# A change to a kernel

A Trainium2 kernel in raw Bass. Each change is traced through the code before it is run; then its result is given, and at the end why.

## The inputs

The reference program's inputs, by name, type and shape:

~~~text
x: float32 [16, 128, 256]
ctx_1024: float32 [16, 128, 256]
mask_1x1xSxS2_ik0: int32 [1, 1, 128, 128]
mask_BxS2_bk0: bool [16, 128]
L0_xattn_wq_w: float32 [256, 256]
L0_xattn_wq_b: float32 [256]
L0_xattn_wk_w: float32 [256, 256]
L0_xattn_wk_b: float32 [256]
L0_xattn_wv_w: float32 [256, 256]
L0_xattn_wv_b: float32 [256]
L0_xattn_out_w: float32 [256, 256]
L0_xattn_out_b: float32 [256]
L0_ffn_w_gate: float32 [8, 256]
L0_ffn_w1: float32 [8, 256, 128]
L0_ffn_w2: float32 [8, 128, 256]
L0_ffn_w3: float32 [8, 256, 128]
L0_ffn_sw1: float32 [256, 256]
L0_ffn_sw2: float32 [256, 256]
L0_ffn_sw3: float32 [256, 256]
L0_ffn_expert_bias: float32 [8]
L1_ffn_router_kernel_DE: float32 [256, 8]
L1_ffn_kernel_gating_EDF: float32 [8, 256, 512]
L1_ffn_kernel_up_EDF: float32 [8, 256, 512]
L1_ffn_kernel_down_EFD: float32 [8, 512, 256]
L2_xattn_Wq: float32 [256, 256]
L2_xattn_bq: float32 [256]
L2_xattn_Wk: float32 [256, 256]
L2_xattn_bk: float32 [256]
L2_xattn_Wv: float32 [256, 256]
L2_xattn_bv: float32 [256]
L2_xattn_Wo: float32 [256, 256]
L2_xattn_bo: float32 [256]
L2_ffn_kernel: float32 [256, 256]
L2_ffn_bias: float32 [256]
L2_ffn_a: float32 [256, 16]
L2_ffn_b: float32 [16, 256]
L3_xattn_Wk1: float32 [256, 256]
L3_xattn_Wq1: float32 [256, 256]
L3_xattn_Wv1: float32 [256, 256]
L3_xattn_Wk2: float32 [256, 256]
L3_xattn_Wq2: float32 [256, 256]
L3_xattn_Wv2: float32 [256, 256]
L3_xattn_W1: float32 [256, 256]
L3_xattn_b1: float32 [256]
L3_xattn_W2: float32 [256, 256]
L3_xattn_b2: float32 [256]
L3_xattn_gamma: float32 [256]
L3_xattn_beta: float32 [256]
L3_ffn_gate_w: float32 [8, 256]
L3_ffn_w1: float32 [8, 1024, 256]
L3_ffn_w2: float32 [8, 256, 1024]
L3_ffn_w3: float32 [8, 1024, 256]
~~~

## The kernel

This version passes the check below. Parts that the changes do not touch are left out, as marked.

~~~python
from contextlib import ExitStack
import concourse.bass as bass
from concourse import mybir
P = 128
TILES = 16
T = 4
GROUPS = TILES // T
STREAMS = 2
TS = T // STREAMS
FIRST = TILES - T
D = 256
KC = D // P
H = 16
HD = D // H
E = 8
NTOK = TILES * P
CAP = NTOK
SLOT = 128
REGION = CAP // SLOT
MOE_TILES = 2 * NTOK // SLOT + E - 1
SPARE = E * REGION
EARLY = 16
LOOPS = {1: (MOE_TILES - EARLY) // 2, 3: MOE_TILES // 2}
ROW = D + 4
# ... lines 25 to 28 left out
HIDS = {1: 512, 3: 1024}
PAIRBLK = [4 * (b + 1) for b in range(4)]
# ... lines 31 to 38 left out
AX = mybir.AxisListType.X
RMAX = bass.bass_isa.ReduceOp.max
ds = bass.ds
# ... lines 42 to 47 left out
UNIT_RING = {"s": SCORE_RING, "p": PROB_RING, "o": PROB_RING}
# ... lines 49 to 57 stand in the diff
        self.ring = 0
# ... lines 59 to 77 left out
        plan = {key: (b, base, per[b], k) for key, (b, base, k) in table.items()}
# ... lines 79 to 81 left out
def job(plan, key, turn):
    b, base, per, k = plan[key]
    return b, turn * per + (base + k + 1)
class Waits:
    def __init__(self, engine):
        self.engine = engine
        self.plan = self.turn = None
    def at_least(self, sem, plan, key, turn, more):
        b, n = job(plan, key, turn)
        _, base, _, k = plan[key]
# ... lines 92 to 99 left out
LATE = range(1, T)
LAST_SHIFT = 1
END = "end"
STEPS = {"phase1": 142,  "moe3": 14, "last": 16}
def build(nc, ins, out):
    x_in, ctx_in, mask_qk, mask_bk = ins["x"], ins["ctx"], ins["mask_qk"], ins["mask_bk"]
# ... lines 106 to 133 left out
    l1_keys = [("xT3", 0), ("xT3", 1), ("lg1",), ("rk",)]
    k1.remove(("lg",))
    at, mid = k1.index(("xT1", 0)), k1.index(("up", 2))
# ... lines 137 to 139 left out
    jf = bp.phase(k1f, GROUPS - 1)
# ... lines 141 to 147 stand in the diff
    def moe_steps(h, kind):
# ... lines 149 to 207 left out
    with ctx:
        def sb(name, shape, dt=F32):
            return ctx.enter_context(nc.sbuf_tensor(name, shape, dt))
        sems = {}
        def sem(name):
            if name not in sems:
                sems[name] = ctx.enter_context(nc.semaphore(name))
            return sems[name]
        bank = [ctx.enter_context(nc.psum_tensor(f"bank{b}", [P, 512], F32)) for b in range(8)]
        bank_full = [sem(f"bank_full{b}") for b in range(8)]
        bank_empty = [sem(f"bank_empty{b}") for b in range(8)]
        xs_dram = nc.dram_tensor("expert_rows_in", ((SPARE + 1) * SLOT, D), F32, kind="Internal").ap()
        xs3_dram = nc.dram_tensor("expert_rows_in3", ((SPARE + 1) * SLOT, ROW), F32, kind="Internal").ap()
        ys_dram = nc.dram_tensor("expert_rows_out", ((SPARE + 1) * SLOT, D), F32, kind="Internal").ap()
        X = sb("x_stream", [P, TILES * D])
        ident = sb("ident", [P, P])
        identb = sb("ident_bf16", [P, P], BF16)
        tri = sb("tri", [P, P], BF16)
        ones = sb("ones", [P, P], BF16)
        neg_half = sb("neg_half", [P, T])
        lower8 = sb("lower8", [P, E, E])
        lower4 = sb("lower4", [P, 4, 4])
        head_of = sb("head_of_row", [P, 8])
        region0 = sb("region_start", [P, E])
# ... lines 232 to 240 left out
        Wr = {1: sb("w_router1", [P, KC, E]), 3: sb("w_router3", [P, KC, E])}
        IDX = sb("slot_index", [P, TILES * 2], U32)
        IDXG = sb("slot_index_group", [P, T * 2], U32)
# ... lines 244 to 246 left out
        WREG = sb("weights", [P, 9984])
        BIG = sb("work", [P, 12288])
        KB, SB = 3, 4
# ... lines 250 to 254 left out
        CG = sb("ctx_rows", [P, T, D])
        CG2 = sb("ctx_rows_layer1", [P, T, D])
        CG2D = sb("ctx_rows_by_dim", [P, T, D])
        NA = sb("norm_rows_layer1", [P, T, D])
# ... lines 259 to 263 left out
        kT = sb("k_cols", [P, KC, T * P])
        qT = sb("q_cols", [P, KC, T * P])
        XN = sb("norm_rows", [P, T, D])
        xT = sb("norm_cols", [P, KC, T * P])
# ... lines 268 to 272 left out
        PRD = [PRDA[:, :], SPAN[:, 8:16, :].rearrange("p h k -> p (h k)")]
# ... lines 274 to 279 left out
        ST = sb("stats", [P, T, 6])
        MV = sb("mean_var", [P, T, 2])
        VE = sb("var_eps", [P, T])
        RS = sb("rstd", [P, T])
        MX = sb("row_max", [P, 64])
        RC = sb("row_rec", [P, 64])
        MX16 = sb("row_max16", [P, T * H])
        RC16 = sb("row_rec16", [P, T * H])
        small = sb("small", [P, 16, T * E])
        cmpa = sb("cmpa", [P, T * E * E])
        cmpb = sb("cmpb", [P, T * E * E])
# ... lines 291 to 293 left out
        RANK = sb("rank", [P, T, E])
        OH = sb("onehot", [P, T, 2, E])
        OHT = sb("onehot_t", [P, T, 2, E])
        SEL = sb("selected", [P, T, E], BF16)
        base = sb("list_len", [P, E])
# ... lines 299 to 308 left out
        INFO = sb("slot_info", [P, 2, 6])
# ... lines 310 to 337 left out
        NX = V0[:, :, :, :].rearrange("p t h n -> p (t h n)")[:, 640:640 + T * ROW].rearrange("p (t n) -> p t n", t=T)
# ... lines 339 to 390 left out
        def per_tile(ps, n=D):
# ... lines 392 to 406 left out
        xg = lambda g, t: X[:, ds((T * g + t) * D, D)]
        xgroup = lambda g: X[:, ds(g * T * D, T * D)].rearrange("p (t n) -> p t n", t=T)
        def bc(ap, n):
            return ap.unsqueeze(len(ap.shape)).to_broadcast(list(ap.shape) + [n])
        def rep(ap, n, at=1):
            s = list(ap.shape)
            return ap.unsqueeze(at).to_broadcast(s[:at] + [n] + s[at:])
# ... lines 414 to 421 left out
        w3loads = [(W3[n], ins["w3" + n]) for n in L3N] + [(KER, ins["kernel"]), (WVV[:, :, 0:D], ins["w3v3"])]
# ... lines 423 to 437 left out
        def _(sp):
# ... lines 439 to 443 left out
            sp.dma_start(CG[:, :, :], ctx_in[0:T, :, :].rearrange("t p n -> p t n")).then_inc(sem("ctx_loaded"), 16)
# ... lines 445 to 460 left out
                sp.dma_start(CG[:, :, :], ctx_in[T:2 * T, :, :].rearrange("t p n -> p t n")).then_inc(sem("ctx_loaded"), 16)
# ... lines 462 to 469 left out
                    sp.dma_start(CG[:, :, :], ctx_in[ds((g + 1) * T, T), :, :].rearrange("t p n -> p t n")).then_inc(sem("ctx_loaded"), 16)
# ... lines 471 to 481 left out
            def experts(layer):
# ... lines 483 to 540 left out
                def early_tiles():
# ... lines 542 to 560 left out
                    for j in range(-1, EARLY - 2):
# ... lines 562 to 566 left out
                        if j >= 0:
# ... lines 568 to 575 stand in the diff
                    filled(jg, 0, ("acc", "ey", EARLY - 2))
# ... lines 577 to 604 left out
                    pair(loop, n, n + 1, True, True)
# ... lines 606 to 617 stand in the diff
            def next_ctx(plan, turn, g):
                b, n = job(plan, ("cT", 1), turn)
                sp.wait_ge(bank_full[b], n + 1)
                sp.dma_start(CG[:, :, :], ctx_in[g * T:(g + 1) * T, :, :].rearrange("t p n -> p t n")).then_inc(sem("ctx_loaded"), 16)
# ... lines 622 to 644 left out
        def _(pe):
            empties = Waits(pe)
            def fill(plan, g, key):
                b = empties.at_least(bank_empty, plan, key, g, 0)
                return bank[b], b
            def ready(plan, g, key):
# ... lines 651 to 660 stand in the diff
# ... lines 661 to 673 left out
            def rows1(plan, g, name, w, src):
                for t in range(T):
                    ps, b = fill(plan, g, (name, t))
# ... lines 677 to 703 stand in the diff
                ready(plan, turn, ("cT", 0))
                ready(plan, turn, ("cT", 1))
                cols(plan, turn, "kT", W0["k"], cT)
                rows1(plan, turn, "v", W0["v"], cT)
                pe.wait_ge(sem("normed"), 2 * g + 1)
# ... lines 709 to 715 left out
                for a, i in att_order:
                    t, j, u, w = i // 2, i % 2, i % KB, i % SB
                    if a == "s":
# ... lines 719 to 721 left out
                        for m in range(KC):
                            for x in range(2):
                                rows = slice(32 * (2 * j + x), 32 * (2 * j + x) + 32)
# ... lines 725 to 761 left out
                pe.wait_ge(sem("normed"), 2 * g + 2)
# ... lines 763 to 852 left out
            def early_tiles(where):
                for j in EARLY_AT[where]:
                    if j + 1 < EARLY:
                        early_up(j + 1)
                    early_down(j)
# ... lines 858 to 934 left out
            def phase3(plan, turn, g, following, prev=None, before=None):
# ... lines 936 to 987 left out
                def router_logits():
                    for u in streams:
                        ready(plan, turn, ("xT7", u))
                    logits(plan, turn, "lg1", Wr[3], kT)
                streams = range(STREAMS)
# ... lines 993 to 999 stand in the diff
                    turned("cT", u, CG)
# ... lines 1001 to 1067 left out
                probs3(0)
# ... lines 1069 to 1075 stand in the diff
                query4(1)
# ... lines 1077 to 1114 left out
            early_tiles("opening")
            routed_start()
            early_tiles("counted")
            for g in range(GROUPS):
                routed(g)
# ... lines 1120 to 1129 stand in the diff
                pe.wait_ge(sem("rows_loaded0"), 16 * ((EARLY // 2 if layer == 1 else LOOPS[3] + 1) + 1))
                turned_rows(first, 0, 0, XS if layer == 1 else XS3)
                experts(layer, 0, "start", 0, first, 0)
# ... lines 1133 to 1148 left out
        def _(act):
            fulls = Waits(act)
            def full(plan, g, key):
                b = fulls.at_least(bank_full, plan, key, g, 1)
                return bank[b], b
            def copy_cols(plan, g, name, dst, bias=None):
                for m in range(KC):
                    ps, b = full(plan, g, (name, m))
                    if bias is None:
                        act.activation(dst[:, m, :], ps[:, :], ACT.Copy).then_inc(bank_empty[b], 1)
                    else:
                        act.activation(dst[:, m, :], ps[:, :], ACT.Identity, bias=col_bias[:, bias, m:m + 1]).then_inc(bank_empty[b], 1)
            def phase1(plan, turn, g, prev):
# ... lines 1162 to 1208 left out
                act.activation(LGA[:, ds(g * T * E, T * E)], ps[:, 0:T * E], ACT.Copy).then_inc(bank_empty[b], 1)
            def router0_exp():
                act.wait_ge(sem("router0_in"), 1)
                act.activation(R0(0), R0(0), ACT.Exp).then_inc(sem("logits_exp"), 1)
            def routed(g):
                ps, b = full(jg, 0, ("ow", g))
                act.activation(OWT, ps[:, :].rearrange("p (t n) -> p t n", t=T), ACT.Copy).then_inc(bank_empty[b], 1)
# ... lines 1216 to 1226 stand in the diff
                u = j % 2
                ps, b = full(jg, 0, ("acc", "ey", j))
                act.wait_ge(sem(f"y_stored{u}"), 16 * (j // 2 + PRIMED))
                act.activation(YS[:, u, :], ps[:, 0:D], ACT.Copy).then_inc(bank_empty[b], 1)
            def early_tiles(where, part=slice(None)):
                for j in EARLY_AT[where][part]:
                    if j + 1 < EARLY:
                        early_silu(j + 1)
                    early_result(j)
            def exps16(count, part=range(T)):
# ... lines 1237 to 1248 stand in the diff
            def experts(layer, i, kind, turn):
# ... lines 1250 to 1278 left out
            def phase3(plan, turn, g, following, prev=None, body=True):
# ... lines 1280 to 1332 left out
                for u in streams:
                    copy("xT5", u, cols_of(xT, u))
                for u in streams:
# ... lines 1336 to 1348 stand in the diff
                copy("q4", 0, cols_of(aT, 0))
# ... lines 1350 to 1367 left out
            early_silu(0)
            early_tiles("opening")
# ... lines 1370 to 1386 stand in the diff
                with act.Fori(0, LOOPS[layer] - 1) as n:
                    experts(layer, n + 1, "loop", n)
                experts(layer, LOOPS[layer], "end", 0)
# ... lines 1390 to 1393 left out
            phase3(j3, 0, 1, 2, 0)
# ... lines 1395 to 1401 stand in the diff
            step = [0, 0, 0]
            turn_of = [0]
            def d(ins):
                ins.then_inc(sem("dve_step"), 1)
                step[2] += 1
                return ins
# ... lines 1408 to 1418 left out
            def full(plan, g, key):
                b = fulls.at_least(bank_full, plan, key, g, 1)
                return bank[b], b
            def evacuated(plan, g, key):
                empties.at_least(bank_empty, plan, key, g, 1)
            def tt(o, a, b, op):
                return dve.tensor_tensor(o, a, b, op)
            def norm_stats(src, eps, which=range(T), stream="", ST=ST, MV=MV, VE=VE):
                lo, hi = which[0], which[-1] + 1
                for t in which:
                    d(dve.bn_stats(ST[:, t, :], src(t)))
                settle()
                alone()
                for t in which:
                    d(dve.bn_aggr(MV[:, t, :], ST[:, t, :]))
                settle()
                dve.tensor_scalar(VE[:, lo:hi], MV[:, lo:hi, 1], eps, None, ALU.add).then_inc(sem("variance" + stream), 1)
            def norm_apply(src, dst, count, last=None, which=range(T), stream=""):
                dve.wait_ge(sem("rstd" + stream), count)
                for t in which:
                    i = dve.tensor_scalar(dst(t), src(t), MV[:, t, 0:1], RS[:, t:t + 1], ALU.subtract, ALU.mult)
                    if t < which[-1] or last is None:
                        d(i)
                    else:
                        i.then_inc(sem(last + stream), 1)
# ... lines 1444 to 1564 left out
            def early_gates(j):
                u = j % 2
                for s in range(HIDS[1] // P // 2):
                    ps, b = full(jg, 0, ("eu", j, s))
                    dve.wait_ge(sem("silu_slots"), HIDS[1] // P // 2 * j + (s + 1))
                    tt(HTE[:, u, 2 * s:2 * s + 2, :], ps[:, 256:512].rearrange("p (c n) -> p c n", c=2),
                       SGE[:, b, :].rearrange("p (c n) -> p c n", c=2), ALU.mult).then_inc(bank_empty[b], 1)
# ... lines 1572 to 1636 left out
            def layer1_pieces(g, powers, shifts, part=range(T)):
# ... lines 1638 to 1687 left out
                pieces += [scale, largest, shift, "shifted", total, inverse]
                for t in part:
# ... lines 1690 to 1703 stand in the diff
                    self.left = list(pieces)
                def some(self, count):
                    for _ in range(count):
                        while self.left and isinstance(self.left[0], str):
                            self.left.pop(0)
                        if self.left:
                            self.left.pop(0)()
                def until(self, mark):
                    while mark in self.left:
# ... lines 1713 to 1820 stand in the diff
# ... lines 1821 to 1974 left out
            def phase3(plan, turn, g, following, prev=None, before=None):
# ... lines 1976 to 2038 left out
                if before is None:
# ... lines 2040 to 2043 left out
# ... lines 2044 to 2051 stand in the diff
                settle()
# ... lines 2053 to 2135 left out
            def last_lists(turn):
                logits_out(j3l, 0)
                lists(j3l, 0, GROUPS - 1, turn, False)
# ... lines 2139 to 2198 left out
            def straight(body):
                step[1] = 0
                body()
                step[0], step[2] = step[0] + step[2], 0
# ... lines 2203 to 2207 left out
            def last_rows():
                last = GROUPS - 1
                late = Pieces(layer1_pieces(last, 2 * last + 1, GROUPS, LATE))
                routed_start(late.some)
                for g in range(GROUPS):
                    routed_pairs(g)
                    late.some(4)
                    for t in range(T):
                        routed_gate(g, t)
# ... lines 2217 to 2223 stand in the diff
                        late.some(5 if j == EARLY_AT[2][0] else 0)
                late.some(6)
                routed_end()
                for j in EARLY_AT["rest"]:
# ... lines 2228 to 2244 stand in the diff
                plan_tiles(False)
                early_gates(j[1])
# ... lines 2247 to 2251 left out
            dve.wait_ge(sem("w3_loaded"), 16 * len(w3loads))
            straight(quantized_weight)
            straight(folded_bias)
            straight(lambda: phase3(j3f, 0, 0, None))
            straight(lambda: phase3(j3a, 0, 0, 1, None, (j3f, 0)))
# ... lines 2257 to 2263 stand in the diff
        def _(pool):
            def alone():
                pool.sem_inc(sem("pool_passed"), 1)
            def power(count, stream=""):
                pool.wait_ge(sem("variance" + stream), count)
                pool.tensor_tensor(RS[:, :], VE[:, :], neg_half[:, :], ALU.pow).then_inc(sem("rstd" + stream), 1)
            def powers(count):
                for u in range(STREAMS):
                    part = slice(u * TS, (u + 1) * TS)
                    pool.wait_ge(sem(f"variance_s{u}"), count)
                    pool.tensor_tensor(RS[:, part], VE[:, part], neg_half[:, part], ALU.pow).then_inc(sem(f"rstd_s{u}"), 1)
            def x_bias(g):
                pool.wait_ge(sem("normed"), 2 * g + 1)
                alone()
                xx = xgroup(g)
                pool.tensor_tensor(xx, xx, rep(row_bias[:, BO0, :], T), ALU.add).then_inc(sem("x_biased"), 1)
            def x_bias_streams(g, name, count, which):
                for u in range(STREAMS):
# ... lines 2282 to 2284 left out
                    pool.tensor_tensor(xx, xx, rep(row_bias[:, which, :], TS), ALU.add).then_inc(sem(f"x_biased_s{u}"), 1)
# ... lines 2286 to 2295 stand in the diff
            def gather(g, turn, u=0):
                pool.tensor_copy(IDXP[:, u, :], IDX[:, ds(g * 2 * T, 2 * T)]).then_inc(sem("gather_index"), 1)
# ... lines 2298 to 2303 left out
            def phase1(plan, turn, g, prev, sent=None):
# ... lines 2305 to 2310 left out
                if prev is not None:
                    power(2 * prev + 2, "_l1")
                power(2 * g + 2)
# ... lines 2314 to 2320 stand in the diff
                powers(6 * g + 2)
# ... lines 2322 to 2325 left out
                for u in range(STREAMS):
# ... lines 2327 to 2330 left out
                    pool.tensor_tensor(n1, n1, rep(row_bias[:, BET, :], TS), ALU.add).then_inc(sem(f"n1_ready_s{u}"), 1)
                powers(6 * g + 4)
                for u in range(STREAMS):
                    pool.wait_ge(sem(f"normed_s{u}"), 3 * g + 3)
                    pool.tensor_tensor(tiles(N2B, u), tiles(N2, u), rep(row_bias[:, BB2, :], TS), ALU.add).then_inc(sem(f"n2_biased_s{u}"), 1)
# ... lines 2336 to 2342 stand in the diff
                if following is not None:
# ... lines 2344 to 2398 left out
            pool.affine_select(out=head_of[:, :], in_=head_of[:, :], pattern=[[HD, 8]], compare_op=ALU.is_ge, fill=0.0,
                               base=HD - 1, channel_multiplier=-1).then_inc(sem("masks_built"), 1)
# ... lines 2401 to 2410 left out
            pool.partition_all_reduce(MX[:, 2:3], MX[:, 1:2], P, RMAX).then_inc(sem("absmax_all"), 1)
# ... lines 2412 to 2415 left out
            query_power(0)
# ... lines 2417 to 2423 stand in the diff
                alone()
# ... lines 2425 to 2428 left out
            start, loop, end = (moe[3][kind][1] for kind in ("start", "loop", "end"))
# ... lines 2430 to 2437 left out
def kernel(**inputs):
# ... lines 2439 to 2469 left out
        gu = np.concatenate([gate, up], axis=2).reshape(E, KC, P, 2 * hid).transpose(0, 2, 1, 3).reshape(E, P, -1)
        dn = down.reshape(E, hid // P, P, D).transpose(0, 2, 1, 3).reshape(E, P, -1)
# ... lines 2472 to 2477 left out
    ins = {n: nc.dram_tensor(f"in_{n}", a.shape, mybir.dt.from_np(a.dtype), kind="ExternalInput").ap() for n, a in arrays.items()}
# ... lines 2479 to 2482 left out
~~~

## The check

Each version is built for the chip and then run in the instruction-level simulator with its race detector on. The run must end, and the outputs must be finite and agree with the reference within bounds. A version can fail by a data race, a semaphore race, a deadlock, NaN or inf, wrong values, a read of memory that it has not written, or a refusal by the build. The simulator fills memory that was never written with NaN and refuses most reads of bytes that still belong to an earlier tile.

## Change 1, to the kernel above

~~~diff
--- before.py
+++ after.py
@@ -49,9 +49,10 @@
 EARLY_RING = [0, 1, 2, 3]
 ROUTED_RING = [4, 5]
 GAP_RING = {"ex": EARLY_RING, "eu": EARLY_RING}
-GAP_RING.update({name: ROUTED_RING for name in ("cnt", "gt", "ow", "gu", "hs", "dn", "xT3", "lg1", "rk")})
-EARLY_AT = {"opening": [0, 1], "counted": [2], 0: [3], 1: [4], 2: [5, 6], 3: [7], "rest": [8, 9], "first": [10, 11],
-            "logits": [12], "lists": [13, 14, 15]}
+GAP_RING.update({name: ROUTED_RING for name in ("cnt", "gt", "ow", "gu", "hs", "dn")})
+GAP_RING.update({name + part: ROUTED_RING for name in ("xT3", "lg1", "rk") for part in "ab"})
+EARLY_AT = {"opening": [0, 1], "counted": [2], 0: [3], 1: [4], 2: [5, 6], 3: [7], "rest": [8, 9], "logits": [10],
+            "ranks": [11, 12], "lists": [13, 14, 15]}
 class BankPlan:
     def __init__(self):
         self.done = [0] * 8
@@ -141,7 +142,9 @@
     gap_keys = [("cnt",), ("gt",)]
     for g in range(GROUPS):
         gap_keys += [("ow", g)] + [("gu", g, t) for t in range(T)] + [("hs", g)]
-    gap_keys += [("dn",)] + l1_keys
+    gap_keys += [("dn",)]
+    for part in "ab":
+        gap_keys += [("xT3" + part, 0), ("xT3" + part, 1), ("lg1" + part,), ("rk" + part,)]
     for j in range(EARLY):
         gap_keys += [("ex", j)] + [("eu", j, c) for c in range(HIDS[1] // P // 2)] + [("acc", "ey", j)]
     jg = bp.phase(gap_keys, 1, None, (), GAP_RING)
@@ -568,8 +571,8 @@
                             filled(jg, 0, ("acc", "ey", j))
                             early_down(j + 2)
                             early_store(j)
-                        if j == EARLY_AT[GROUPS - 1][-1]:
-                            load_third_phase()
+                        if j >= EARLY_AT[GROUPS - 1][-1]:
+                            load_third_phase(j - EARLY_AT[GROUPS - 1][-1])
                     filled(jg, 0, ("eu", EARLY - 2, h - 1))
                     sp.wait_ge(sem("tiles_planned"), 1)
                     load_up(0, 0)
@@ -606,12 +609,13 @@
                 pair(loop, loops - 2, loops - 1, True, False)
                 store(end, 0, 1, 2 * loops - 1, loops - 1)
                 store(end, 0, 0, 2 * loops, loops)
-            def load_third_phase():
-                b, n = job(jg, ("dn",), 0)
-                sp.wait_ge(bank_full[b], n + 1)
-                for dst, src in w3loads:
+            def load_third_phase(share):
+                if share == 0:
+                    b, n = job(jg, ("dn",), 0)
+                    sp.wait_ge(bank_full[b], n + 1)
+                    sp.dma_start(CG[:, :, :], ctx_in[0:T, :, :].rearrange("t p n -> p t n")).then_inc(sem("ctx_loaded"), 16)
+                for dst, src in w3loads[3 * share:3 * share + 3]:
                     sp.dma_start(dst, src).then_inc(sem("w3_loaded"), 16)
-                sp.dma_start(CG[:, :, :], ctx_in[0:T, :, :].rearrange("t p n -> p t n")).then_inc(sem("ctx_loaded"), 16)
             ctx_loads()
             sp.wait_ge(sem("results_zeroed"), 16 * yrows.shape[0])
             experts(1)
@@ -651,10 +655,10 @@
                 empties.at_least(bank_empty, plan, key, g, 1)
             def mm(o, l, r, a=True, z=True):
                 return pe.matmul(o, l, r, start=a, stop=z)
-            def turn_rows(plan, g, name, rows):
+            def turn_rows(plan, g, name, rows, part=range(T)):
                 for c in range(KC):
                     ps, b = fill(plan, g, (name, c))
-                    for t in range(T):
+                    for t in part:
                         m = pe.transpose(ps[:, t * P:(t + 1) * P], rows[:, t, c * P:(c + 1) * P], ident[:, :])
                     m.then_inc(bank_full[b], 1)
             def cols(plan, g, name, w, src):
@@ -677,27 +681,27 @@
                     for c in range(KC):
                         last = mm(ps[:, 0:D], src[:, c, t * P:(t + 1) * P], w[:, c, :], c == 0, c == KC - 1)
                     last.then_inc(bank_full[b], 1)
-            def logits(plan, g, name, w, src=xT):
+            def logits(plan, g, name, w, src=xT, part=range(T)):
                 ps, b = fill(plan, g, (name,))
-                for t in range(T):
+                for t in part:
                     for c in range(KC):
                         last = mm(ps[:, t * E:(t + 1) * E], src[:, c, t * P:(t + 1) * P], w[:, c, :], c == 0, c == KC - 1)
                 last.then_inc(bank_full[b], 1)
-            def list_ranks(plan, g, turn):
-                ps, b = fill(plan, g, ("rk",))
+            def list_ranks(plan, g, turn, part=range(T), name=""):
+                ps, b = fill(plan, g, ("rk" + name,))
                 pe.wait_ge(sem("selected"), turn + 1)
-                for t in range(T):
-                    for s in range(t + 1):
-                        mm(ps[:, t * E:(t + 1) * E], tri[:, :] if s == t else ones[:, :], SEL[:, s, :], s == 0, s == t)
-                for s in range(T):
-                    last = mm(ps[:, T * E:(T + 1) * E], ones[:, :], SEL[:, s, :], s == 0, s == T - 1)
+                for t in part:
+                    for s in range(part[0], t + 1):
+                        mm(ps[:, t * E:(t + 1) * E], tri[:, :] if s == t else ones[:, :], SEL[:, s, :], s == part[0], s == t)
+                for s in part:
+                    last = mm(ps[:, T * E:(T + 1) * E], ones[:, :], SEL[:, s, :], s == part[0], s == part[-1])
                 last.then_inc(bank_full[b], 1)
-            def layer1_logits(plan, turn, g):
+            def layer1_logits(plan, turn, g, part=range(T), name=""):
                 pe.wait_ge(sem("normed_l1"), g + 1)
-                turn_rows(plan, turn, "xT3", NA)
-                ready(plan, turn, ("xT3", 0))
-                ready(plan, turn, ("xT3", 1))
-                logits(plan, turn, "lg1", Wr[1], kT)
+                turn_rows(plan, turn, "xT3" + name, NA, part)
+                ready(plan, turn, ("xT3" + name, 0))
+                ready(plan, turn, ("xT3" + name, 1))
+                logits(plan, turn, "lg1" + name, Wr[1], kT, part)
             def phase1(plan, turn, g, prev):
                 pe.wait_ge(sem("ctx_loaded"), 16 * (g + 1))
                 turn_rows(plan, turn, "cT", CG)
@@ -993,7 +997,7 @@
                 if before is END:
                     router_cols(g)
                     router_logits()
-                    list_ranks(plan, turn, g + GROUPS)
+                    list_ranks(plan, turn, g + (GROUPS + 1))
                     return
                 def ctx_cols(g, u):
                     pe.wait_ge(sem("ctx_loaded"), 16 * (g + (GROUPS + 1)))
@@ -1069,7 +1073,7 @@
                 values3(2)
                 values3(3)
                 if prev is not None:
-                    list_ranks(plan, turn, prev + GROUPS)
+                    list_ranks(plan, turn, prev + (GROUPS + 1))
                 query4(0)
                 weighted("o3", 0, VV)
                 probs3(1)
@@ -1120,10 +1124,12 @@
                 early_tiles(g)
             routed_end()
             early_tiles("rest")
-            early_tiles("first")
-            layer1_logits(jg, 0, GROUPS - 1)
+            layer1_logits(jg, 0, GROUPS - 1, LATE, "a")
             early_tiles("logits")
-            list_ranks(jg, 0, GROUPS - 1)
+            list_ranks(jg, 0, GROUPS - 1, LATE, "a")
+            early_tiles("ranks")
+            layer1_logits(jg, 0, GROUPS, range(1), "b")
+            list_ranks(jg, 0, GROUPS, range(1), "b")
             early_tiles("lists")
             def all_experts(layer):
                 first, start, loop = (moe[layer][kind][1] for kind in ("first", "start", "loop"))
@@ -1216,11 +1222,13 @@
                 for t in range(T):
                     ps, b = full(jg, 0, ("gu", g, t))
                     act.activation(SGR[:, t, :, :], ps[:, :].rearrange("p (k n) -> p k n", k=2)[:, :, 0:HID0], ACT.Silu).then_inc(sem("routed_silu"), 1)
-            def early_silu(j):
+            def early_silu(j, amid=None):
                 u = j % 2
                 ps, b = full(jg, 0, ("ex", j))
                 act.activation(xsT[:, 2 + u, :, :], ps[:, 0:D].rearrange("p (c n) -> p c n", c=KC), ACT.Copy).then_inc(bank_empty[b], 1)
                 for s in range(HIDS[1] // P // 2):
+                    if s == 1 and amid is not None:
+                        amid()
                     ps, b = full(jg, 0, ("eu", j, s))
                     act.activation(SGE[:, b, :], ps[:, 0:256], ACT.Silu).then_inc(sem("silu_slots"), 1)
             def early_result(j):
@@ -1237,12 +1245,19 @@
                 rows = EXTRA[:, 1024 + 256 * part[0]:1024 + 256 * (part[-1] + 1)]
                 act.wait_ge(sem("shifted16"), count)
                 act.activation(rows, rows, ACT.Exp).then_inc(sem("probs16"), 1)
-            def router_exp(turn):
+            def router_exp(turn, part=range(T)):
+                rows = small[:, 1, part[0] * E:(part[-1] + 1) * E]
                 act.wait_ge(sem("router_in"), 2 * turn + 1)
-                act.activation(small[:, 1, :], small[:, 1, :], ACT.Exp).then_inc(sem("router_exp"), 1)
-            def pair_exp(turn):
+                act.activation(rows, rows, ACT.Exp).then_inc(sem("router_exp"), 1)
+            def pair_exp(turn, part=range(T)):
+                rows = small[:, 8, part[0]:part[-1] + 1]
                 act.wait_ge(sem("router_in"), 2 * turn + 2)
-                act.activation(small[:, 8, 0:T], small[:, 8, 0:T], ACT.Exp).then_inc(sem("router_exp"), 1)
+                act.activation(rows, rows, ACT.Exp).then_inc(sem("router_exp"), 1)
+            def last_cols(name, part):
+                at = slice(part[0] * P, (part[-1] + 1) * P)
+                for m in range(KC):
+                    ps, b = full(jg, 0, (name, m))
+                    act.activation(kT[:, m, at], ps[:, at], ACT.Copy).then_inc(bank_empty[b], 1)
             def router_exps(turn):
                 router_exp(turn)
                 pair_exp(turn)
@@ -1336,13 +1351,13 @@
                     copy("xT6", u, cols_of(xT, u))
                     copy("q3", u, cols_of(qT, u))
                 if prev is not None:
-                    router_exp(prev + GROUPS)
+                    router_exp(prev + (GROUPS + 1))
                 for u in streams:
                     exps(1, "s3", u)
                 values3(0)
                 values3(1)
                 if prev is not None:
-                    pair_exp(prev + GROUPS)
+                    pair_exp(prev + (GROUPS + 1))
                 turned_probs("p3", 0)
                 values3(2)
                 values3(3)
@@ -1370,17 +1385,19 @@
             early_tiles("counted")
             for g in range(GROUPS):
                 routed(g)
-                if g == LAST_SHIFT:
-                    exps16(GROUPS, LATE)
-                early_tiles(g)
+                for j in EARLY_AT[g]:
+                    early_silu(j + 1, (lambda: exps16(GROUPS, LATE)) if g == LAST_SHIFT else None)
+                    early_result(j)
             early_tiles("rest")
-            early_tiles("first", slice(0, 1))
+            last_cols("xT3a", LATE)
+            router_exp(GROUPS - 1, LATE)
+            early_tiles("logits")
+            pair_exp(GROUPS - 1, LATE)
             exps16(GROUPS + 1, range(1))
-            early_tiles("first", slice(1, None))
-            copy_cols(jg, 0, "xT3", kT)
-            router_exp(GROUPS - 1)
-            early_tiles("logits")
-            pair_exp(GROUPS - 1)
+            early_tiles("ranks")
+            last_cols("xT3b", range(1))
+            router_exp(GROUPS, range(1))
+            pair_exp(GROUPS, range(1))
             early_tiles("lists")
             def all_experts(layer):
                 experts(layer, 0, "start", 0)
@@ -1395,7 +1412,7 @@
             phase3(j3, 1, 2, 3, 1)
             phase3(j3e, 0, GROUPS - 1, None, GROUPS - 2)
             phase3(j3l, 0, GROUPS - 1, None, None, END)
-            router_exps(2 * GROUPS - 1)
+            router_exps(2 * GROUPS)
             all_experts(3)
         @block.vector
         def _(dve):
@@ -1690,14 +1707,14 @@
                     own(t, value_products, value_sum)
                 pieces += [divide, add]
                 return pieces
-            def layer1_rows_out(g, powers):
+            def layer1_rows_out(g, powers, part=range(T)):
                 def out_stats():
                     settle()
                     alone()
-                    norm_stats(lambda t: xg(g, t), 1e-5, stream="_l1")
+                    norm_stats(lambda t: xg(g, t), 1e-5, part, stream="_l1")
                 def out_rows():
                     dve.wait_ge(sem("norm_rows_free"), g + PRIMED)
-                    norm_apply(lambda t: xg(g, t), lambda t: NA[:, t, :], powers, "normed", stream="_l1")
+                    norm_apply(lambda t: xg(g, t), lambda t: NA[:, t, :], powers, "normed", part, stream="_l1")
                 return [out_stats, out_rows, "end"]
             class Pieces:
                 def __init__(self, pieces):
@@ -1713,108 +1730,115 @@
                         p = self.left.pop(0)
                         if not isinstance(p, str):
                             p()
-            def logits_out(plan, turn):
-                ps, b = full(plan, turn, ("lg1",))
-                dve.tensor_copy(sm(2), ps[:, 0:T * E].rearrange("p (t e) -> p t e", t=T)).then_inc(bank_empty[b], 1)
-            def list_weights(plan, plan_turn, g, turn, of_probs):
-                v = sm(3) if of_probs else sm(2)
-                two = sm(4, 2)
+            def logits_out(plan, turn, part=range(T), name=""):
+                lo, hi = part[0], part[-1] + 1
+                ps, b = full(plan, turn, ("lg1" + name,))
+                dve.tensor_copy(sm(2)[:, lo:hi, :], ps[:, lo * E:hi * E].rearrange("p (t e) -> p t e", e=E)).then_inc(bank_empty[b], 1)
+            def list_weights(plan, plan_turn, g, turn, of_probs, part=range(T), name=""):
+                lo, hi, n_t = part[0], part[-1] + 1, len(part)
+                ls = lambda i, n=E: sm(i, n)[:, lo:hi, :]
+                rank_of, selected, onehot, weighed = RANK[:, lo:hi, :], SEL[:, lo:hi, :], OH[:, lo:hi, :, :], OHT[:, lo:hi, :, :]
+                v = ls(3) if of_probs else ls(2)
+                two = ls(4, 2)
                 n = E
-                gt = cmpa[:, 0:T * n * n].rearrange("p (t i j) -> p t i j", t=T, i=n)
-                eq = cmpb[:, 0:T * n * n].rearrange("p (t i j) -> p t i j", t=T, i=n)
+                gt = cmpa[:, 0:n_t * n * n].rearrange("p (t i j) -> p t i j", t=n_t, i=n)
+                eq = cmpb[:, 0:n_t * n * n].rearrange("p (t i j) -> p t i j", t=n_t, i=n)
                 def largest():
-                    evacuated(plan, plan_turn, ("lg1",))
-                    d(dve.tensor_reduce(MX[:, 0:T], sm(2), AX, ALU.max))
+                    evacuated(plan, plan_turn, ("lg1" + name,))
+                    d(dve.tensor_reduce(MX[:, lo:hi], ls(2), AX, ALU.max))
                 def shift():
                     settle()
-                    tt(sm(1), sm(2), bc(MX[:, 0:T], E), ALU.subtract).then_inc(sem("router_in"), 1)
+                    tt(ls(1), ls(2), bc(MX[:, lo:hi], E), ALU.subtract).then_inc(sem("router_in"), 1)
                 def above():
-                    d(tt(gt, rep(sm(2), n, 2), bc(sm(2), n), ALU.is_gt))
+                    d(tt(gt, rep(ls(2), n, 2), bc(ls(2), n), ALU.is_gt))
                 def equal():
-                    d(tt(eq, rep(sm(2), n, 2), bc(sm(2), n), ALU.is_equal))
+                    d(tt(eq, rep(ls(2), n, 2), bc(ls(2), n), ALU.is_equal))
                 def equal_before():
                     settle()
-                    d(tt(eq, eq, rep(lower8[:, :, :], T), ALU.mult))
+                    d(tt(eq, eq, rep(lower8[:, :, :], n_t), ALU.mult))
                 def ahead():
                     settle()
                     d(tt(gt, gt, eq, ALU.add))
                 def ranks():
                     settle()
-                    d(dve.tensor_reduce(RANK[:, :, :], gt, AX, ALU.add))
+                    d(dve.tensor_reduce(rank_of, gt, AX, ALU.add))
                 def select():
                     settle()
-                    dve.tensor_scalar(SEL[:, :, :], RANK[:, :, :], 2.0, None, ALU.is_lt).then_inc(sem("selected"), 1)
+                    dve.tensor_scalar(selected, rank_of, 2.0, None, ALU.is_lt).then_inc(sem("selected"), 1)
                 def choices():
-                    d(dve.tensor_scalar(OH[:, :, 0, :], RANK[:, :, :], 0.0, None, ALU.is_equal))
-                    d(dve.tensor_scalar(OH[:, :, 1, :], RANK[:, :, :], 1.0, None, ALU.is_equal))
+                    d(dve.tensor_scalar(onehot[:, :, 0, :], rank_of, 0.0, None, ALU.is_equal))
+                    d(dve.tensor_scalar(onehot[:, :, 1, :], rank_of, 1.0, None, ALU.is_equal))
                 def probs():
                     dve.wait_ge(sem("router_exp"), 2 * turn + 1)
                     if of_probs:
-                        d(dve.tensor_reduce(MX[:, T:2 * T], sm(1), AX, ALU.add))
+                        d(dve.tensor_reduce(MX[:, T + lo:T + hi], ls(1), AX, ALU.add))
                         settle()
-                        d(dve.reciprocal(RC[:, 0:T], MX[:, T:2 * T]))
+                        d(dve.reciprocal(RC[:, lo:hi], MX[:, T + lo:T + hi]))
                         settle()
-                        d(tt(sm(3), sm(1), bc(RC[:, 0:T], E), ALU.mult))
+                        d(tt(ls(3), ls(1), bc(RC[:, lo:hi], E), ALU.mult))
                 def chosen():
                     settle()
-                    d(tt(OHT[:, :, :, :], OH[:, :, :, :], rep(v, 2, 2), ALU.mult))
+                    d(tt(weighed, onehot, rep(v, 2, 2), ALU.mult))
                 def chosen_two():
                     settle()
-                    d(dve.tensor_reduce(two, OHT[:, :, :, :], AX, ALU.add))
+                    d(dve.tensor_reduce(two, weighed, AX, ALU.add))
                 def difference():
                     settle()
-                    tt(small[:, 8, 0:T], two[:, :, 1], two[:, :, 0], ALU.subtract).then_inc(sem("router_in"), 1)
+                    tt(small[:, 8, lo:hi], two[:, :, 1], two[:, :, 0], ALU.subtract).then_inc(sem("router_in"), 1)
                 return [largest, shift, above, equal, equal_before, ahead, ranks, select, choices, probs, chosen, chosen_two, difference]
-            def list_places(plan, plan_turn, g, turn, of_probs):
+            def list_places(plan, plan_turn, g, turn, of_probs, part=range(T), name=""):
+                lo, hi, n_t = part[0], part[-1] + 1, len(part)
+                ls = lambda i, n=E: sm(i, n)[:, lo:hi, :]
+                onehot, weighed = OH[:, lo:hi, :, :], OHT[:, lo:hi, :, :]
                 cw = CW[:, ds(g * 2 * T, 2 * T)].rearrange("p (t k) -> p t k", k=2)
                 def denominator():
                     dve.wait_ge(sem("router_exp"), 2 * turn + 2)
-                    d(dve.tensor_scalar(small[:, 5, 0:T], small[:, 8, 0:T], 1.0, None, ALU.add))
+                    d(dve.tensor_scalar(small[:, 5, lo:hi], small[:, 8, lo:hi], 1.0, None, ALU.add))
                 def first():
                     settle()
-                    d(dve.reciprocal(small[:, 6, 0:T], small[:, 5, 0:T]))
+                    d(dve.reciprocal(small[:, 6, lo:hi], small[:, 5, lo:hi]))
                 def second():
                     settle()
-                    d(tt(small[:, 7, 0:T], small[:, 6, 0:T], small[:, 8, 0:T], ALU.mult))
+                    d(tt(small[:, 7, lo:hi], small[:, 6, lo:hi], small[:, 8, lo:hi], ALU.mult))
                     if of_probs:
-                        d(dve.tensor_copy(cw[:, :, 0], small[:, 6, 0:T]))
+                        d(dve.tensor_copy(cw[:, lo:hi, 0], small[:, 6, lo:hi]))
                 def keep():
                     settle()
-                    d(dve.tensor_copy(cw[:, :, 1], small[:, 7, 0:T]))
+                    d(dve.tensor_copy(cw[:, lo:hi, 1], small[:, 7, lo:hi]))
                 def facts():
                     settle()
                     d(dve.tensor_copy(NX[:, :, D], TOKEN[:, g * T:(g + 1) * T]))
-                    d(tt(NX[:, :, D + 2], small[:, 6, 0:T], small[:, 7, 0:T], ALU.subtract))
-                    d(dve.tensor_copy(NX[:, :, D + 3], small[:, 7, 0:T]))
+                    d(tt(NX[:, :, D + 2], small[:, 6, lo:hi], small[:, 7, lo:hi], ALU.subtract))
+                    d(dve.tensor_copy(NX[:, :, D + 3], small[:, 7, lo:hi]))
                 def first_choice():
-                    d(tt(OHT[:, :, 0, :], OH[:, :, 0, :], rep(region0[:, :], T), ALU.mult))
+                    d(tt(weighed[:, :, 0, :], onehot[:, :, 0, :], rep(region0[:, :], n_t), ALU.mult))
                 def first_expert():
                     settle()
-                    d(dve.tensor_reduce(NX[:, :, D + 1], OHT[:, :, 0, :], AX, ALU.add))
+                    d(dve.tensor_reduce(NX[:, :, D + 1], weighed[:, :, 0, :], AX, ALU.add))
                 def place():
-                    ps, b = full(plan, plan_turn, ("rk",))
-                    d(tt(sm(10), ps[:, 0:T * E].rearrange("p (t e) -> p t e", t=T), rep(base[:, :], T), ALU.add))
+                    ps, b = full(plan, plan_turn, ("rk" + name,))
+                    d(tt(ls(10), ps[:, lo * E:hi * E].rearrange("p (t e) -> p t e", e=E), rep(base[:, :], n_t), ALU.add))
                 def lengthen():
                     settle()
-                    ps, b = full(plan, plan_turn, ("rk",))
+                    ps, b = full(plan, plan_turn, ("rk" + name,))
                     tt(base[:, :], base[:, :], ps[:, T * E:(T + 1) * E], ALU.add).then_inc(bank_empty[b], 1)
-                    d(tt(sm(11), sm(10), rep(region0[:, :], T), ALU.add))
+                    d(tt(ls(11), ls(10), rep(region0[:, :], n_t), ALU.add))
                 def of_choice():
                     settle()
-                    d(tt(OHT[:, :, :, :], OH[:, :, :, :], rep(sm(11), 2, 2), ALU.mult))
+                    d(tt(weighed, onehot, rep(ls(11), 2, 2), ALU.mult))
                 def slots():
                     settle()
-                    d(dve.tensor_reduce(sm(12, 2), OHT[:, :, :, :], AX, ALU.add))
+                    d(dve.tensor_reduce(ls(12, 2), weighed, AX, ALU.add))
                 def found():
                     settle()
                     if of_probs:
-                        d(dve.tensor_copy(IDX[:, ds(g * 2 * T, 2 * T)], small[:, 12, 0:2 * T]))
-                    dve.tensor_copy(IDXG[:, :], small[:, 12, 0:2 * T]).then_inc(sem("slots_found"), 1)
-                    evacuated(plan, plan_turn, ("rk",))
+                        d(dve.tensor_copy(IDX[:, ds(g * 2 * T + 2 * lo, 2 * n_t)], small[:, 12, 2 * lo:2 * hi]))
+                    dve.tensor_copy(IDXG[:, 2 * lo:2 * hi], small[:, 12, 2 * lo:2 * hi]).then_inc(sem("slots_found"), 1)
+                    evacuated(plan, plan_turn, ("rk" + name,))
                 kept = [keep] if of_probs else [facts, first_choice, first_expert]
                 return [denominator, first, second] + kept + [place, lengthen, of_choice, slots, found]
-            def lists(plan, plan_turn, g, turn, of_probs):
-                for piece in list_weights(plan, plan_turn, g, turn, of_probs) + list_places(plan, plan_turn, g, turn, of_probs):
+            def lists(plan, plan_turn, g, turn, of_probs, part=range(T), name=""):
+                for piece in list_weights(plan, plan_turn, g, turn, of_probs, part, name) + list_places(plan, plan_turn, g, turn, of_probs, part, name):
                     piece()
                 settle()
             plan_row = lambda i: t8[:, i, :]
@@ -2044,8 +2068,8 @@
                     for u in streams:
                         maxima(0, "s2", u)
                     return
-                weights = Pieces([] if prev is None else list_weights(plan, turn, prev, prev + GROUPS, False)).some
-                places = Pieces([] if prev is None else list_places(plan, turn, prev, prev + GROUPS, False)).some
+                weights = Pieces([] if prev is None else list_weights(plan, turn, prev, prev + (GROUPS + 1), False)).some
+                places = Pieces([] if prev is None else list_places(plan, turn, prev, prev + (GROUPS + 1), False)).some
                 in3, r3, n1, n2 = (lambda t: IN3[:, t, :]), (lambda t: R3[:, t, :]), (lambda t: N1[:, t, :]), (lambda t: N2[:, t, :])
                 for u in streams:
                     inverse(0, "s2", u, before[0], before[1])
@@ -2217,7 +2241,8 @@
                         late.some(1)
                     if g == LAST_SHIFT:
                         late.until("shifted")
-                    late.some(1)
+                    else:
+                        late.some(1)
                     routed_sum(g)
                     for j in EARLY_AT[g]:
                         early_gates(j)
@@ -2228,17 +2253,27 @@
                     early_gates(j)
                     late.some(7)
                 late.some(len(late.left))
-                first = Pieces(layer1_pieces(last, 2 * last + 2, GROUPS + 1, range(1)) + layer1_rows_out(last, 2 * last + 3))
-                a, z = EARLY_AT["first"]
-                first.some(5)
-                early_gates(a)
-                first.until("shifted")
-                early_gates(z)
-                first.until("end")
-                logits_out(jg, 0)
+                one = range(1)
+                rows = Pieces(layer1_rows_out(last, 2 * last + 2, LATE))
+                first = Pieces(layer1_pieces(last, 2 * last + 3, GROUPS + 1, one) + layer1_rows_out(last, 2 * last + 4, one))
+                weights = Pieces(list_weights(jg, 0, last, last, True, LATE, "a"))
+                places = Pieces(list_places(jg, 0, last, last, True, LATE, "a"))
+                rows.until("end")
+                first.some(6)
+                logits_out(jg, 0, LATE, "a")
+                weights.some(8)
                 for j in EARLY_AT["logits"]:
                     early_gates(j)
-                lists(jg, 0, GROUPS - 1, GROUPS - 1, True)
+                first.some(3)
+                weights.some(5)
+                first.until("shifted")
+                places.some(9)
+                for j in EARLY_AT["ranks"]:
+                    early_gates(j)
+                    first.some(7)
+                first.until("end")
+                logits_out(jg, 0, one, "b")
+                lists(jg, 0, last, GROUPS, True, one, "b")
             def last_plan():
                 j = EARLY_AT["lists"]
                 early_gates(j[0])
@@ -2257,7 +2292,7 @@
             straight(lambda: phase3(j3, 0, 1, 2, 0, (j3a, 0)))
             straight(lambda: phase3(j3, 1, 2, 3, 1, (j3, 0)))
             straight(lambda: phase3(j3e, 0, GROUPS - 1, None, GROUPS - 2, (j3, 1)))
-            straight(lambda: last_lists(2 * GROUPS - 1))
+            straight(lambda: last_lists(2 * GROUPS))
             straight(lambda: plan_tiles(True))
             all_experts(3)
         @block.gpsimd
@@ -2286,10 +2321,10 @@
             def query_power(g):
                 pool.wait_ge(sem("variance_q"), g + 1)
                 pool.tensor_tensor(RSQ[:, :], VEQ[:, :], neg_half[:, :], ALU.pow).then_inc(sem("rstd_q"), 1)
-            def scatter(turn, rows, rows_to=xs_dram):
+            def scatter(turn, rows, rows_to=xs_dram, part=range(T)):
                 pool.wait_ge(sem("slots_found"), turn + 1)
                 alone()
-                for t in range(T):
+                for t in part:
                     for k in range(2):
                         pool.indirect_dma_start(out=rows_to, out_offset=bass.IndirectOffsetOnAxis(ap=IDXG[:, 2 * t + k:2 * t + k + 1], axis=0),
                                                 in_=rows[:, t, :], in_offset=None).then_inc(sem("rows_sent"), 16)
@@ -2314,7 +2349,9 @@
             def layer1(g):
                 for n in range(3):
                     power(2 * g + (n + 1), "_l1")
-                scatter(g, NA)
+                scatter(g, NA, xs_dram, LATE)
+                power(2 * g + 4, "_l1")
+                scatter(g + 1, NA, xs_dram, range(1))
             def phase3(g, following, prev):
                 powers(6 * g + 1)
                 x_bias_streams(g, "normed", 3 * g + 1, BF2)
@@ -2336,7 +2373,7 @@
                 if prev == 0:
                     pool.wait_ge(sem("lists3_zeroed"), 16 * zrows3.shape[0])
                 if prev is not None:
-                    scatter(prev + GROUPS, NX, xs3_dram)
+                    scatter(prev + (GROUPS + 1), NX, xs3_dram)
                 if following is not None:
                     query_power(following)
                 powers(6 * g + 5)
@@ -2417,7 +2454,7 @@
             x_bias_streams(0, "query", 1, BO2)
             for g in range(GROUPS):
                 phase3(g, g + 1 if g < GROUPS - 1 else None, g - 1 if g else None)
-            scatter(2 * GROUPS - 1, NX, xs3_dram)
+            scatter(2 * GROUPS, NX, xs3_dram)
             def add_rows(plan, turn, u, n):
                 b, k = job(plan, ("acc", "y", u), turn)
                 pool.wait_ge(bank_empty[b], k + 1)
~~~

### Trace

1. Hunks in order.
   - `GAP_RING`/`gap_keys`: `xT3`, `lg1`, `rk` become `a` and `b` keys, all on banks 4 and 5. `EARLY_AT` gives 10 to "logits", 11 and 12 to "ranks".
   - SP: third-phase loads go out three per trip from j = 7, with the CG load first.
   - PE: `turn_rows`, `logits`, `list_ranks`, `layer1_logits` take `part`; phase 3 turns become `+ (GROUPS + 1)`; the tail runs a (tiles 1..3), then b (tile 0).
   - ACT: `amid` in `early_silu`; `router_exp`/`pair_exp` by part; `last_cols` into kT.
   - DVE: list pieces by part on `small`, RANK, SEL, OH, OHT, CW, IDX, IDXG; new tail order.
   - Pool: `scatter` by part, a fourth `power`, a second scatter, shifted turns.

2. Do the list turns still agree on every engine? Turns 0 to 2 belong to the first groups, a is 3, b is `GROUPS` = 4. Phase 3 uses `prev + 5` = 5, 6, 7 for prev 0, 1, 2. END has g = 3, giving 8; `last_lists(2 * GROUPS)`, `router_exps(2 * GROUPS)` and `scatter(2 * GROUPS, ...)` are 8 too.
   - `selected`: PE waits 4 for a, 5 for b, 6 for prev 0, and 9 at the end. Each list adds one.
   - `router_in`: a makes 7 and 8, b makes 9 and 10; `router_exp(3)` waits 7, `pair_exp(3)` 8, `router_exp(4)` 9, `pair_exp(4)` 10. `probs` waits 7 and 9, `denominator` 8 and 10.
   - `slots_found`: the scatters wait 4 and 5.
   All agree.

3. The `_l1` powers: previously 7, 8, 9. Now pool does `2*3+1..2*3+3` = 7, 8, 9, scatters a, then does `2 * g + 4` = 10. DVE asks for 7 (late), `2*last+2` = 8 (rows of a), `2*last+3` = 9 (first), `2*last+4` = 10 (rows of b), and produces its variances in that order. Power 10 stands behind scatter a, which needs `slots_found` = 4. DVE runs `places.some(9)` before b's `out_rows`. The list from `list_places` with `of_probs` is denominator, first, second, keep, place, lengthen, of_choice, slots, found: exactly nine, so `found` has run. Consistent.

4. `power` writes all of RS and reads all of VE. Can power 8 meet DVE's write of VE[0]? `rows.until("end")` includes the wait on `rstd_l1` 8, and `first` starts after it. Can power 9 overwrite RS[1:4] while a's `norm_apply` reads it? Variance 9 comes from a later instruction on DVE, whose queue the Trainium skill calls strict FIFO; `norm_stats` also settles several instructions in between. The last row's instruction increments `normed_l1` instead of `dve_step`, so settle does not count it, but at least two settled stages follow behind it. The increment to 9 is attached to a DVE compute instruction behind that read, so Pool's wait for it covers the read.

5. Banks 4 and 5 alternate in key order xT3a0, xT3a1, lg1a, rka, xT3b0, xT3b1, lg1b, rkb. Each fill waits on the key two earlier: lg1a on xT3a0 (emptied by `last_cols`), rka on xT3a1, xT3b0 on lg1a (`logits_out`), xT3b1 on rka (`lengthen`), lg1b on xT3b0, rkb on xT3b1. PE issues in that order. Every filled key has an evacuator with one increment. Tile 0's transposes fill columns 0:128 and `last_cols` copies only 0:128; a fills and copies 128:512. Nothing unwritten is read: `lg1` a writes columns 8:32 and is read at `lo * E:hi * E` = 8:32; the rank totals are at 32:40 in both parts.

6. Can the four engines block each other in the tail? PE: down(9), xT3a, lg1a, up(11), down(10), rka, up(12), down(11), up(13), down(12), xT3b, lg1b, rkb. ACT: result(9), `last_cols` a, exp(3), silu(11), result(10), pair_exp(3), exps16(5), silu(12), result(11), silu(13), result(12), `last_cols` b. DVE: gates 9, rows a, six `first` pieces, `logits_out` a, eight weights (to `select`), gates 10, three `first` pieces, five weights, until "shifted", places, gates 11, seven `first` pieces, gates 12, the rest of `first`, list b.
   - `probs` a needs exp(3): ACT reaches it with router_in 7 from `shift`, already issued.
   - result(10) needs down(10), which needs gates 10, ahead of `probs`.
   - pair_exp(3) needs `difference`, the thirteenth weight piece: 8 + 5 = 13.
   - `place` needs rka: PE has `selected` 4 from the eighth piece.
   - gates 11 needs silu(11), before pair_exp(3) on ACT.

7. One danger remains there: if `first.some(6)` plus `first.some(3)` ran past "shifted", `total` would wait for exps16(5), behind pair_exp(3), behind later DVE pieces: a deadlock. The piece builder is partly left out. The printed end has `scale, largest, shift, "shifted", total, inverse`, value pieces per tile, `divide, add`. The two `first.some(7)` calls would hold total, inverse, divide, add, two row pieces and eight value pieces; if the key side is alike, eight plus scale, largest and shift exceed nine. That is an inference, not a closing line.

8. `amid` in group 1: ACT runs ex 5 and eu (5,0), then exps16(4). In the ring, ex 5 is index 15 (bank 3, previously eu(3,1)), eu(5,0) is index 16 (bank 0, previously ex 4), eu(5,1) index 17 (bank 1, previously eu(4,0), freed by gates 4). DVE passes "shifted" and gates 4 without needing exps16, because the `else` removes the trailing `late.some(1)`. The next late piece, `total`, follows in group 2. No cycle. `early_silu(j + 1)` reaches 8 at most here.

9. Data of the two parts. SEL for a is tiles 1..3, with sums from `part[0]`; `lengthen` adds a's totals to base, and b then counts from the longer base. The order inside an expert's list changes, but slots stay unique. `small[:, 12, 2 * lo:2 * hi]`, IDX at `g * 2 * T + 2 * lo` and `cw[:, lo:hi]` index alike. b writes IDXG[0:2] while scatter a may read IDXG[2:8]; those are disjoint. NA[0] is written after the `norm_rows_free` wait, and scatter a and xT3a read only NA[1:4]. kT columns are disjoint as well. cmpa/cmpb are reused by b on DVE after settles. Scatter counts total six plus two DMAs, so `rows_sent` still ends eight higher.

10. SP: j runs to `EARLY - 3` = 13, so shares 0..6 cover up to 21 loads; `L3N` is left out. Fewer than the length would hang DVE at `16 * len(w3loads)`. The `dn` wait at share 0 precedes all later shares in program order, so overwritten weights are free as before. `ctx_loaded` still rises once by 16.

11. Operands: sliced dim-1 views with broadcasts keep at most four dimensions, for instance `gt` as [P, n_t, 8, 8]. `OH` slices keep the partition dimension. ACT's partial `small` rows are plain SBUF.

12. Forecast: every counter, bank hand-over and slice that can be seen agrees. The riskiest new access is b's IDXG and NA row 0 beside scatter a, closed by `IDXG[:, 2 * lo:2 * hi]` and `for t in part`. What remains open is the unseen piece count before "shifted" and the number of third-phase loads. A pass is expected, with a deadlock as the next most likely result.

Verdict before the run: it passes the check (chance of passing: 82 in 100).

### Result

The version passed the check. It also gave the right result on a Trainium2 chip.

## Why change 1 passed

A near version deadlocked:

~~~text
DeadlockException: Deadlock detected!
simulate(): machine quiescent with 44 timeline(s) still parked — deadlock:
  core 0 I-10139: parked on SemWait { wait: SyncWait { sync_type: semaphore, id: 187, ant_name: Some("variance_l1"), wait_mode: sem_ge_imm, wait_value: Some(8), wait_reg: None }, receive_overhead_ns: 35 }
  core 0 I-3412: parked on SemWait { wait: SyncWait { sync_type: semaphore, id: 109, ant_name: Some("bank_empty1"), wait_mode: sem_ge_imm, wait_value: Some(42), wait_reg: None }, receive_overhead_ns: 29 }
[cut]
~~~

From that version to this one:

~~~diff
--- before.py
+++ after.py
@@ -1223,9 +1223,11 @@
                     ps, b = full(jg, 0, ("gu", g, t))
                     act.activation(SGR[:, t, :, :], ps[:, :].rearrange("p (k n) -> p k n", k=2)[:, :, 0:HID0], ACT.Silu).then_inc(sem("routed_silu"), 1)
-            def early_silu(j):
+            def early_silu(j, amid=None):
                 u = j % 2
                 ps, b = full(jg, 0, ("ex", j))
                 act.activation(xsT[:, 2 + u, :, :], ps[:, 0:D].rearrange("p (c n) -> p c n", c=KC), ACT.Copy).then_inc(bank_empty[b], 1)
                 for s in range(HIDS[1] // P // 2):
+                    if s == 1 and amid is not None:
+                        amid()
                     ps, b = full(jg, 0, ("eu", j, s))
                     act.activation(SGE[:, b, :], ps[:, 0:256], ACT.Silu).then_inc(sem("silu_slots"), 1)
@@ -1385,7 +1387,5 @@
                 routed(g)
                 for j in EARLY_AT[g]:
-                    early_silu(j + 1)
-                    if g == LAST_SHIFT:
-                        exps16(GROUPS, LATE)
+                    early_silu(j + 1, (lambda: exps16(GROUPS, LATE)) if g == LAST_SHIFT else None)
                     early_result(j)
             early_tiles("rest")
@@ -2242,5 +2242,6 @@
                     if g == LAST_SHIFT:
                         late.until("shifted")
-                    late.some(1)
+                    else:
+                        late.some(1)
                     routed_sum(g)
                     for j in EARLY_AT[g]:
~~~

The tightest place is group 1. On DVE, `late.until("shifted")` is followed by `routed_sum(g)` and then `early_gates(4)`. On ACT, `early_silu(5)` needs `("eu", 5, 1)`, which shares bank 1 of `EARLY_RING` with `("eu", 4, 0)` (indices 17 and 13). PE can refill that bank only after `early_gates(4)`.

The near version ran `exps16(GROUPS, LATE)` after all of `early_silu(5)`, while DVE's unconditional `late.some(1)` issued `total`, which (its body is left out) should need those exponentials, before `early_gates(4)`. DVE then waits for ACT, ACT for PE, and PE for DVE. The message shows `bank_empty1` parked at 42, likely PE's refill. The wait on `variance_l1` 8 is likely Pool's `power`, held up downstream.

Here `amid()` runs at `s == 1`, after `("eu", 5, 0)`, whose bank 0 is freed by ACT's own copy of `("ex", 4)`. The `else` also leaves `total` until group 2. Either guard alone seems to break the cycle (not run). The kernel before the change called `exps16` ahead of `early_tiles(g)`. The rule comes from the code: in-order waits and a four-bank ring. The chip run also gave the right result.

The trace in hindsight. The forecast was right. Step 8 decided it: index 17 on bank 1 is "freed by gates 4", and the `else` lets DVE reach gates 4 without `exps16`. It credits the `else`; `amid` is the second guard, whose separate effect it did not draw out. One number is loose: step 9's "`rows_sent` still ends eight higher" counts DMAs; `.then_inc(sem("rows_sent"), 16)` raises the semaphore by 8 * 16 = 128, as before the change. Step 7's piece count before "shifted" and step 10's load count rested on left-out lines; the pass shows neither hangs. Step 4's small `RS` risk was left as a guess; no race was reported.

To carry over. When a change moves an ACT step past a bank-ring fill, check that the DVE step awaiting it does not stand before the DVE evacuation which frees the bank for that fill.
